# A change to a kernel

A Trainium2 kernel in raw Bass. Each change is traced through the code before it is run; then its result is given, and at the end why.

## The inputs

From the reference program:

~~~python
kernel_name = 'mk_metaformer_d1_conv_nchw256_r4_142b62'
_drawn_inputs = setup_inputs
def setup_inputs(seed: int=0):
    np.random.seed(seed)
    _w = jnp.asarray
    def _rec_inputs():
        import jax
        import jax.numpy as jnp
        _gk = jax.random.key(seed)
        x = -0.0003929 + 0.9999 * jax.random.normal(jax.random.fold_in(_gk, 1), (16, 64, 32, 32), jnp.float32)
        return x
    x = _rec_inputs()
    def _L0_conv_setup():
        import jax, jax.numpy as jnp
        import numpy as np
        from jax import lax
        DN = ('NCHW', 'OHWI', 'NCHW')
        key = jax.random.key(seed)
        k1, k2 = jax.random.split(key)
        N, C_IN, H, W, C_OUT, K = (16, 64, 32, 32, 64, 3)
        x = jax.random.normal(k1, (N, C_IN, H, W), dtype=jnp.float32)
        stdv = 1.0 / np.sqrt(C_IN * K * K)
        weight = jax.random.uniform(k2, (C_OUT, K, K, C_IN), dtype=jnp.float32, minval=-stdv, maxval=stdv)
        return {'x': x, 'weight': weight}
    _L0_conv_all = _L0_conv_setup()
    _L0_conv_in = {k: v for k, v in _L0_conv_all.items() if k in ('weight',)}
    del _L0_conv_all
    def _L0_ffn_setup():
        import math
        import jax, jax.numpy as jnp
        import numpy as np
        CAPACITY_FACTOR = 1.25
        TOP_K = 2
        LN_EPS = 1e-05
        def _layer_norm(x, gamma, beta):
            mu = jnp.mean(x, axis=-1, keepdims=True)
            var = jnp.var(x, axis=-1, keepdims=True)
            return (x - mu) * jax.lax.rsqrt(var + LN_EPS) * gamma + beta
        key = jax.random.key(seed)
        ks = jax.random.split(key, 4)
        B, S, D, F, E = (8, 1024, 64, 128, 8)
        x = jax.random.normal(ks[0], (B, S, D), dtype=jnp.float32)
        Wr = jax.random.normal(ks[1], (D, E), dtype=jnp.float32) / np.sqrt(D)
        br = jnp.zeros((E,), jnp.float32)
        W1 = jax.random.normal(ks[2], (E, D, F), dtype=jnp.float32) / np.sqrt(D)
        b1 = jnp.zeros((E, F), jnp.float32)
        W2 = jax.random.normal(ks[3], (E, F, D), dtype=jnp.float32) / np.sqrt(F)
        b2 = jnp.zeros((E, D), jnp.float32)
        gamma = jnp.ones((D,), jnp.float32)
        beta = jnp.zeros((D,), jnp.float32)
        return {'x': x, 'Wr': Wr, 'br': br, 'W1': W1, 'b1': b1, 'W2': W2, 'b2': b2, 'gamma': gamma, 'beta': beta}
    _L0_ffn_all = _L0_ffn_setup()
    _L0_ffn_in = {k: v for k, v in _L0_ffn_all.items() if k in ('Wr', 'br', 'W1', 'b1', 'W2', 'b2', 'gamma', 'beta')}
    del _L0_ffn_all
    return {'x': x, 'L0_conv_weight': _L0_conv_in['weight'], 'L0_ffn_Wr': _L0_ffn_in['Wr'], 'L0_ffn_br': _L0_ffn_in['br'], 'L0_ffn_W1': _L0_ffn_in['W1'], 'L0_ffn_b1': _L0_ffn_in['b1'], 'L0_ffn_W2': _L0_ffn_in['W2'], 'L0_ffn_b2': _L0_ffn_in['b2'], 'L0_ffn_gamma': _L0_ffn_in['gamma'], 'L0_ffn_beta': _L0_ffn_in['beta']}
def setup_inputs(seed=0):
    import zlib
    import numpy as np
    out = dict(_drawn_inputs(seed))
    spreads = {'L0_ffn_br': (0.0, 0.1),
     'L0_ffn_b1': (0.0, 0.8),
     'L0_ffn_b2': (0.0, 0.8),
     'L0_ffn_gamma': (1.0, 0.6),
     'L0_ffn_beta': (0.0, 0.8)}
    factors = {'L0_ffn_Wr': 8.0}
    for name, (base, spread) in spreads.items():
        noise = np.random.default_rng([zlib.crc32(name.encode()), seed]).standard_normal(out[name].shape)
        drawn = base * np.exp(spread * noise) if base else spread * noise
        out[name] = jnp.asarray(drawn.astype(out[name].dtype))
    for name, factor in factors.items():
        out[name] = (out[name] * factor).astype(out[name].dtype)
    return out
~~~

## The kernel

This version passes the check below.

~~~python
from contextlib import ExitStack
import numpy as np
import concourse.bass as bass
from concourse import mybir
N_IMG, CH, H, W = 16, 64, 32, 32
TOK = H * W
PAIRS = N_IMG // 2
EXPERTS, FFN = 8, 128
HALF = TOK // 2
ROWS_HALF = H // 2
PW = W + 2
PADDED = (H + 2) * PW
REGIONS = 2 * PADDED
QUARTER = TOK // 4
EPS_LN = 1e-5
CAPACITY = float(-(-N_IMG * TOK * 5 // (4 * EXPERTS)))
RSTD_SCALE = 128.0
W1_SCALE = 64.0
C_CENTER, C_SUM, C_IOTA8, C_PART, C_EYE, C_ONES = 0, 128, 160, 168, 169, 185
C_LOAD = C_ONES + 128
C32 = C_LOAD + 16
C_NEGMEAN, C_SPREAD, C_ID16 = 0, 128, 640
C16 = C_ID16 + 64
GROUP = [(0, 1), (2, 3), (4, 5), (6, 7)]
GROUPS = len(GROUP)
SQ_SLOTS = 3
GROUP += [(PAIRS + p,) for p in range(PAIRS)]
GROUP_OF = {n: g for g, members in enumerate(GROUP) for n in members}
VAR_AT = {2: 0, 4: 1}
SPREAD_EARLY = {4: 1}
SPREAD_AT = {3: (0,), 5: (2, 3)}
SPREAD_BANK = (5, 5, 5, 0, 5, 2, 5, 2)
EARLY = 4
FILL_START, FILL_CONV, FILL_SPREAD, FILL_UP, FILL_LAST = 7, 4, 17, (3, 6, 8), (6, 18)
MAGIC = float(0x5F3759DF)
ZERO_OF = [0, 1, 1, 1, 2, 2, 2, 2]
def constants():
    c = np.zeros((128, C32), np.float32)
    for b in (0, 64):
        c[b:b + 64, C_CENTER + b:C_CENTER + b + 64] = np.eye(64) - 1.0 / CH
        c[b:b + 64, C_SUM + b // 64] = 1.0 / CH
    c[:, C_IOTA8:C_IOTA8 + 8] = np.arange(8) - 8
    c[:, C_PART] = np.arange(128)
    c[0:16, C_EYE:C_EYE + 16] = np.eye(16)
    c[:, C_ONES:C_ONES + 128] = 1.0
    c[:, C_LOAD:C_LOAD + 16] = TOK / CAPACITY
    d = np.zeros((128, C16), np.float16)
    for b in (0, 64):
        d[b:b + 64, C_NEGMEAN + b:C_NEGMEAN + b + 64] = -1.0 / CH
    for j in range(4):
        for b in (0, 1):
            for part in (0, 2):
                d[32 * j + part + b, C_SPREAD + 128 * j + 64 * b:C_SPREAD + 128 * j + 64 * b + 64] = 1 / RSTD_SCALE
    d[0:64, C_ID16:C_ID16 + 64] = np.eye(64)
    return c, d
def metaformer(nc, x, conv_w, Wr, br, W1, b1, W2, b2, gamma, beta, const32, const16, out):
    F32, F16, I32, F8 = mybir.dt.float32, mybir.dt.float16, mybir.dt.int32, mybir.dt.float8e4
    ALU, ACT, AX = mybir.AluOpType, mybir.ActivationFunctionType, mybir.AxisListType
    LO, HI = slice(0, 64), slice(64, 128)
    IMG = (LO, HI)
    x_pairs = x.rearrange("(q b) c h w -> q (b c) (h w)", b=2)
    out_pairs = out.rearrange("(q b) c h w -> q (b c) (h w)", b=2)
    with ExitStack() as ctx:
        def sb(name, shape, dt=F32):
            return ctx.enter_context(nc.sbuf_tensor(name, shape, dt))
        def sem(name):
            return ctx.enter_context(nc.semaphore(name))
        xs = sb("xs", [128, PAIRS, TOK])
        us = sb("us", [128, PAIRS, TOK])
        conv16 = sb("conv16", [128, PAIRS, TOK], F16)
        split = sb("split", [128, PAIRS, 2, TOK], F16)
        signs = sb("signs", [128, PAIRS, REGIONS], F8)
        stack = sb("stack", [128, 3, 2, REGIONS], F8)
        zeros = sb("zeros", [128, HALF], F16)
        edge = sb("edge", [128, PADDED], F16)
        uh = sb("uh", [128, 2, TOK], F16)
        ul = sb("ul", [128, 2, TOK], F16)
        sq = sb("sq", [128, SQ_SLOTS, TOK])
        hid = signs[:].rearrange("q p n -> q (p n)").bitcast(F32)[:, 0:4 * TOK]\
            .rearrange("q (k b n) -> q k b n", k=2, b=2)
        var_t = sb("var_t", [128, HALF])
        stat = sb("stat", [128, 4, 16, 2])
        rstd_s = sb("rstd_s", [128, 16, 32], F16)
        rstd_t = sb("rstd_t", [128, 2, HALF], F16)
        c32 = sb("c32", [128, C32])
        c16 = sb("c16", [128, C16], F16)
        cw = sb("cw", [64, 3, 3, 64])
        cws = sb("cws", [64, 3, 3, 64], F16)
        cwp = sb("cwp", [64, 3, 64], F16)
        cwo = sb("cwo", [64, 2, 3, 2, 2, 64], F16)
        cwT = sb("cwT", [128, 2, 3, 2, 64], F16)
        w1f = sb("w1f", [128, EXPERTS, FFN])
        w1s = sb("w1s", [128, EXPERTS, 2, FFN], F16)
        w2f = sb("w2f", [128, EXPERTS, CH])
        w2m = sb("w2m", [128, EXPERTS])
        w2sel = sb("w2sel", [128, 2, 2, PAIRS, CH])
        b1f = sb("b1f", [EXPERTS, FFN])
        b2f = sb("b2f", [EXPERTS, CH])
        b2m = sb("b2m", [EXPERTS, 1])
        wr = sb("wr", [128, EXPERTS])
        brs = sb("brs", [N_IMG, EXPERTS])
        gam = sb("gam", [128, 1])
        bet = sb("bet", [128, 1])
        warm = sb("warm", [128, 1])
        usum = sb("usum", [128, PAIRS])
        ublk = sb("ublk", [128, 2, PAIRS])
        logit, expo, weight = (sb(n, [N_IMG, 2, EXPERTS]) for n in ("logit", "expo", "weight"))
        relief = sb("relief", [N_IMG, EXPERTS])
        neg_top = sb("neg_top", [N_IMG, 2])
        total = sb("total", [N_IMG, 3])
        inverse = sb("inverse", [N_IMG, 3])
        top8 = sb("top8", [N_IMG, 8])
        top8_at = sb("top8_at", [N_IMG, 8], mybir.dt.uint32)
        top_shifted = sb("top_shifted", [N_IMG, 2])
        top_exp = sb("top_exp", [N_IMG, 2])
        diag = sb("diag", [N_IMG, 2, 2, N_IMG])
        picks = sb("picks", [128, 2, N_IMG])
        offs = sb("offs", [1, 2, 32], I32)
        hot = sb("hot", [EXPERTS, 32])
        wden = sb("wden", [EXPERTS, 2, N_IMG])
        b1sel = sb("b1sel", [128, 32])
        b2sel = sb("b2sel", [128, PAIRS])
        ps = ctx.enter_context(nc.psum_tensor("ps", [128, 8, 512], F32))
        cen_ps = [(ps[:, b, :], ps[:, c, :]) for b, c in ((0, 1), (5, 6), (0, 1), (4, 7)) + ((0, 1),) * (PAIRS - 4)]
        conv_ps = [ps[:, b:b + 2, :] for b in (2,) * (PAIRS - 1) + (0,)]
        var_ps = ps[:, 4, :]
        spread_ps = [ps[:, b:b + 2, :] for b in SPREAD_BANK]
        misc_ps = ps[:, 7, :]
        picks_ps = (ps[:, 5, 0:32], ps[:, 6, 0:32])
        b1_ps = ps[:, 4, 0:32]
        b2_ps = ps[:, 7, 112:112 + PAIRS]
        hid_ps = (ps[:, 0:2, :], ps[:, 2:4, :])
        y_ps = ps[:, 5:7, :]
        def out_spread_ps(p, h):
            return ps[:, 7, :] if p < PAIRS - 2 else ps[:, 2 * (PAIRS - 1 - p) + h, :]
        s_x0 = [sem(f"x_half_loaded{h}") for h in range(2)]
        s_x = [sem(f"x_loaded{p}") for p in range(PAIRS)]
        s_c32 = sem("const32_loaded")
        s_c16c = sem("const16_loaded")
        s_cw = sem("conv_weights_loaded")
        s_w1 = sem("w1_loaded")
        s_w2 = sem("w2_loaded")
        s_w = sem("weights_loaded")
        s_zero = sem("zeroed")
        s_zero_v = sem("rstd_columns_zeroed")
        s_cw_sign = sem("conv_weight_signs")
        s_cw_prep = sem("conv_weight_steps")
        s_cw_ord = sem("conv_weights_ordered")
        s_cw_tr = sem("conv_weights_turned")
        s_cw_done = sem("conv_weights_ready")
        s_w1h = sem("w1_high")
        s_w1l = sem("w1_low")
        s_w2c = sem("w2_steps")
        s_cen = sem("centred")
        s_sign0 = sem("first_signs_done")
        s_sign = sem("signs_done")
        s_keep = sem("centred_kept")
        s_edge = sem("edge_products")
        s_prod0 = sem("first_products_done")
        s_prod = sem("products_done")
        s_stack = [sem(f"stacked{b}") for b in range(3)]
        s_conv = sem("conv_done")
        s_c16 = sem("conv16_done")
        s_cc = sem("conv_centred")
        s_xc = sem("residual_centred")
        s_sq = sem("squares_done")
        s_var = sem("variances_done")
        s_vt = sem("variances_turned")
        s_vc = sem("variances_compact")
        s_newton = sem("rstd_steps")
        s_high = sem("rstd_high_part")
        s_rh = sem("rstd_high")
        s_rl = sem("rstd_low")
        s_rt = sem("rstd_rows")
        s_sp = sem("rstd_spread")
        s_u = sem("tokens_done")
        s_uh = sem("token_high")
        s_ul = sem("token_low")
        s_split = [sem(f"token_split{p}") for p in range(PAIRS)]
        s_ublk = sem("token_sums")
        s_route_pe = sem("route_products")
        s_route = {n: sem(n) for n in (
            "logits", "shift1", "weights1", "relief", "scaled", "shift2", "shift3", "top", "inverse",
            "diagonals", "offsets", "picks", "hot", "dense", "biases")}
        s_route_act = sem("route_scalar_steps")
        s_res = sem("residual_done")
        s_w2s = sem("w2_selected")
        s_up = sem("up_projected")
        s_gelu = sem("hidden_done")
        s_down = sem("down_projected")
        s_z = sem("mixture_centred")
        s_zr = sem("normalised")
        s_sp2 = sem("rstd_spread2")
        s_o = sem("output_done")
        s_beta = sem("beta_added")
        s_o_pool = sem("output_done_by_pool")
        s_out = sem("output_stored")
        block = ctx.enter_context(nc.Block())
        def padded(ap):
            return ap.rearrange("q (r c) -> q r c", c=PW)
        @block.sync
        def _(sp):
            for h in range(2):
                at = slice(h * HALF, (h + 1) * HALF)
                sp.dma_start(xs[:, 0, at], x_pairs[0][:, at]).then_inc(s_x0[h], 16)
            for p in range(1, 4):
                sp.dma_start(xs[:, p, :], x_pairs[p]).then_inc(s_x[p], 16)
            def load_weights(p):
                if p == 1:
                    for b in range(2):
                        sp.dma_start(w1f[IMG[b], :, :], W1.rearrange("e d f -> d e f")).then_inc(s_w1, 16)
                elif p == 2:
                    sp.dma_start(w2f[:], W2.rearrange("e f d -> f e d")).then_inc(s_w2, 16)
                    sp.dma_start(b2f[:], b2).then_inc(s_w2, 16)
                elif p == 3:
                    sp.dma_start(b1f[:], b1).then_inc(s_w, 16)
                    sp.dma_start(brs[:], br.rearrange("(o e) -> o e", o=1).broadcast_to([N_IMG, EXPERTS]))\
                        .then_inc(s_w, 16)
                elif p in (4, 5):
                    b = IMG[p - 4]
                    sp.dma_start(wr[b, :], Wr).then_inc(s_w, 16)
                    sp.dma_start(gam[b, :], gamma.rearrange("(d o) -> d o", o=1)).then_inc(s_w, 16)
                    sp.dma_start(bet[b, :], beta.rearrange("(d o) -> d o", o=1)).then_inc(s_w, 16)
            def stack_signs(p, b):
                shifted = signs[IMG[b], p, 1:PADDED].rearrange("q (o n) -> q o n", o=1)\
                    .broadcast_to([64, 2, PADDED - 1])
                dst = stack[IMG[1 - b], p % 3, b, :].rearrange("q (o n) -> q o n", o=2)[:, :, 0:PADDED - 1]
                sp.dma_start(dst, shifted).then_inc(s_stack[p % 3], 16)
            def stack_own(p, b, regions):
                at = slice(PADDED * regions[0], PADDED * (regions[-1] + 1))
                sp.dma_start(stack[IMG[b], p % 3, b, at], signs[IMG[b], p, at]).then_inc(s_stack[p % 3], 16)
            def stack_pair(p):
                if p == 0:
                    sp.wait_ge(s_sign0, 2)
                    for b in range(2):
                        stack_signs(0, b)
                        stack_own(0, b, (0,))
                    sp.wait_ge(s_prod0, 1)
                    for b in range(2):
                        stack_own(0, b, (1,))
                    return
                sp.wait_ge(s_prod, p)
                if p >= 3:
                    sp.wait_ge(s_conv, 2 * (p - 2))
                for b in range(2):
                    stack_own(p, b, (0, 1))
                    stack_signs(p, b)
            def split_pair(p):
                sp.wait_ge(s_ul, p + 1)
                for b in range(2):
                    sp.dma_start(split[IMG[b], p, b, :], uh[IMG[b], p % 2, :]).then_inc(s_split[p], 16)
                    sp.dma_start(split[IMG[1 - b], p, b, :], ul[IMG[b], p % 2, :]).then_inc(s_split[p], 16)
            for p in range(PAIRS):
                stack_pair(p)
                if p + 4 < PAIRS:
                    sp.dma_start(xs[:, p + 4, :], x_pairs[p + 4]).then_inc(s_x[p + 4], 16)
                load_weights(p)
            for p in range(EARLY):
                split_pair(p)
            for p in range(PAIRS - 1):
                if p + EARLY < PAIRS:
                    split_pair(p + EARLY)
                if p < PAIRS - 3:
                    sp.wait_ge(s_o, p + 1)
                else:
                    sp.wait_ge(s_o_pool, p - (PAIRS - 3) + 1)
                sp.dma_start(out_pairs[p], xs[:, p, :]).then_inc(s_out, 16)
            for h in range(2):
                at = slice(h * HALF, (h + 1) * HALF)
                if h == 0:
                    sp.wait_ge(s_o_pool, 3)
                else:
                    sp.wait_ge(s_o, PAIRS - 3 + 1)
                sp.dma_start(out_pairs[PAIRS - 1][:, at], xs[:, PAIRS - 1, at]).then_inc(s_out, 16)
            sp.wait_ge(s_out, 16 * (PAIRS + 1))
        @block.tensor
        def _(pe):
            def centre(p, h):
                if p == 0:
                    pe.wait_ge(s_x0[h], 16)
                elif h == 0:
                    pe.wait_ge(s_x[p], 16)
                if p == 0 and h == 0:
                    pe.wait_ge(s_c32, 16)
                if p == 3 and h == 1:
                    pe.wait_ge(s_cw_done, 1)
                elif h == 0 and p in (2, 4):
                    pe.wait_ge(s_keep, p - 1)
                elif h == 0 and p > 4:
                    pe.wait_ge(s_keep, p)
                nc.tensor.matmul(cen_ps[p][h], c32[:, C_CENTER:C_CENTER + 128],
                                 xs[:, p, h * HALF:(h + 1) * HALF], start=True, stop=True).then_inc(s_cen, 1)
            def turn_conv_weights():
                pe.wait_ge(s_cw_ord, 6)
                pe.wait_ge(s_c16c, 16)
                tr = misc_ps[:, 0:384].bitcast(F16).rearrange("q (n o) -> q n o", o=64)
                n = 0
                for b in range(2):
                    for r in range(3):
                        for h in range(2):
                            mm = nc.tensor.transpose(tr[:, n, :], cwo[:, b, r, h, :, :].rearrange("o t i -> o (t i)"),
                                                     c16[0:64, C_ID16:C_ID16 + 64])
                            n += 1
                mm.then_inc(s_cw_tr, 1)
            def convolve(p, halves=(0, 1)):
                if 0 in halves:
                    pe.wait_ge(s_stack[p % 3], 64 * (p // 3 + 1) + (32 if p % 3 == 0 else 0))
                if p == 0:
                    pe.wait_ge(s_cw_done, 1)
                for h in halves:
                    if 1 <= p < PAIRS - 1:
                        pe.wait_ge(s_xc, 2 * (p - 1) + h + 1)
                    elif p == PAIRS - 1:
                        pe.wait_ge(s_u, 4)
                    for r in range(3):
                        for t in range(2):
                            for b in range(2):
                                rows = padded(stack[:, p % 3, b, t * PADDED:(t + 1) * PADDED])
                                at = ROWS_HALF * h + r
                                mm = nc.tensor.matmul(conv_ps[p][IMG[b], h, :], cwT[:, b, r, t, :],
                                                      rows[:, at:at + ROWS_HALF, t:t + W],
                                                      start=(r == 0 and t == 0), stop=(r == 2 and t == 1),
                                                      skip_group_check=True)
                    mm.then_inc(s_conv, 1)
            def centre_conv(p, h):
                pe.wait_ge(s_c16, 2 * p + h + 1)
                nc.tensor.matmul(conv_ps[p][:, h, :], c16[:, C_NEGMEAN:C_NEGMEAN + 128],
                                 conv16[:, p, h * HALF:(h + 1) * HALF], start=False, stop=True,
                                 skip_group_check=True).then_inc(s_cc, 1)
            def variances(g):
                pairs = len(GROUP[g])
                pe.wait_ge(s_sq, GROUP[g][-1] + 1 + (g == len(GROUP) - 1))
                if g == 0:
                    pe.wait_ge(s_keep, 4)
                else:
                    pe.wait_ge(s_vt, g)
                run = pairs * QUARTER
                for j in range(4):
                    at = j * run % TOK
                    runs = sq[:, GROUP[g][j * run // TOK] % SQ_SLOTS, at:at + run]
                    mm = nc.tensor.matmul(var_ps[32 * j:32 * j + 32, 0:run], c32[:, C_SUM:C_SUM + 32],
                                          runs, start=True, stop=True)
                mm.then_inc(s_var, 1)
            def spread(p):
                g = GROUP_OF[p]
                if p == GROUP[g][0]:
                    pe.wait_ge(s_rt, g + 1)
                if p == 0:
                    pe.wait_ge(s_keep, 2)
                elif p == 3:
                    pe.wait_ge(s_keep, PAIRS)
                elif p == 5:
                    pe.wait_ge(s_xc, 2 * (PAIRS - 1))
                else:
                    before = max(q for q in range(p) if SPREAD_BANK[q] == SPREAD_BANK[p])
                    pe.wait_ge(s_u, before + 1)
                for h in range(2):
                    if len(GROUP[g]) == 1:
                        for j in range(2):
                            q = 2 * h + j
                            mm = nc.tensor.matmul(spread_ps[p][:, h, j * QUARTER:(j + 1) * QUARTER],
                                                  c16[:, C_SPREAD + 128 * q:C_SPREAD + 128 * (q + 1)],
                                                  rstd_t[:, g % 2, 0:QUARTER], start=True, stop=True)
                    else:
                        q = 2 * (p - GROUP[g][0]) + h
                        mm = nc.tensor.matmul(spread_ps[p][:, h, :],
                                              c16[:, C_SPREAD + 128 * q:C_SPREAD + 128 * (q + 1)],
                                              rstd_t[:, g % 2, :], start=True, stop=True)
                mm.then_inc(s_sp, 1)
            def fill(n, bank=4):
                for i in range(n):
                    nc.tensor.matmul(ps[:, bank, :], zeros[:, 0:128], zeros[:], start=True, stop=True)
            pe.wait_ge(s_zero_v, 1)
            fill(FILL_START)
            for p in range(4):
                for h in range(2):
                    centre(p, h)
                if p == 0:
                    turn_conv_weights()
            fill(FILL_CONV, 2)
            for p in range(PAIRS - 2):
                convolve(p)
                if p in SPREAD_EARLY:
                    spread(SPREAD_EARLY[p])
                if p + 4 < PAIRS:
                    centre(p + 4, 0)
                centre_conv(p, 0)
                centre_conv(p, 1)
                if p + 4 < PAIRS:
                    centre(p + 4, 1)
                for q in SPREAD_AT.get(p, ()):
                    spread(q)
                if p in VAR_AT:
                    variances(VAR_AT[p])
            convolve(6, (0,))
            variances(2)
            convolve(6, (1,))
            centre_conv(6, 0)
            convolve(7, (0,))
            centre_conv(6, 1)
            convolve(7, (1,))
            centre_conv(7, 0)
            centre_conv(7, 1)
            spread(4)
            spread(5)
            variances(GROUPS - 1)
            fill(FILL_SPREAD, 0)
            spread(6)
            spread(7)
            fill(FILL_UP[2], 0)
            pe.wait_ge(s_ublk, 3)
            pe.wait_ge(s_w, 16 * 8)
            nc.tensor.matmul(misc_ps[0:N_IMG, 0:8], ublk[:].rearrange("q b n -> q (b n)"), wr[:],
                             start=True, stop=True).then_inc(s_route_pe, 1)
            fill(FILL_UP[0], 0)
            pe.wait_ge(s_route["weights1"], 1)
            nc.tensor.matmul(misc_ps[0:N_IMG, 8:16], c32[0:N_IMG, C_LOAD:C_LOAD + N_IMG], weight[:, 0, :],
                             start=True, stop=True).then_inc(s_route_pe, 1)
            fill(FILL_UP[1], 0)
            def picks_everywhere(i):
                pe.wait_ge(s_route["diagonals"], 2 - i)
                nc.tensor.matmul(picks_ps[i], c32[0:N_IMG, C_ONES:C_ONES + 128],
                                 diag[:, i, :, :].rearrange("q k n -> q (k n)"), start=True,
                                 stop=True).then_inc(s_route_pe, 1)
            picks_everywhere(1)
            def chosen_b1():
                pe.wait_ge(s_route["hot"], 1)
                nc.tensor.matmul(b1_ps, b1f[:], hot[:], start=True, stop=True).then_inc(s_route_pe, 1)
            def chosen_b2():
                pe.wait_ge(s_route["dense"], 2)
                for b in range(2):
                    mm = nc.tensor.matmul(b2_ps[IMG[b], :], b2f[:], wden[:, 0, b * PAIRS:(b + 1) * PAIRS],
                                          start=True, stop=True)
                mm.then_inc(s_route_pe, 1)
            def up(p, k, b):
                u = 2 * (2 * p + k) + b
                e = pe.value_load(offs[0:1, 0, k * 16 + b * PAIRS + p:k * 16 + b * PAIRS + p + 1],
                                  min_val=0, max_val=(EXPERTS - 1) * 2 * FFN)
                if k == 0:
                    pe.wait_ge(s_split[p], 64)
                if u >= 2:
                    pe.wait_ge(s_gelu, u - 1)
                table = w1s[:].rearrange("q e s f -> q (e s f)")
                for h in range(2):
                    for part in range(2):
                        mm = nc.tensor.matmul(hid_ps[b][:, h, :], table[:, bass.ds(e + part * FFN, FFN)],
                                              split[:, p, b, h * HALF:(h + 1) * HALF],
                                              start=(part == 0), stop=(part == 1))
                mm.then_inc(s_up, 1)
            def down(p, k, halves=(0, 1)):
                if 0 in halves:
                    pe.wait_ge(s_gelu, 2 * (2 * p + k) + 2)
                    pe.wait_ge(s_w2s, 4 * p + 2 * k + 2)
                    if k == 0 and p >= 1:
                        pe.wait_ge(s_z, p)
                for h in halves:
                    for b in range(2):
                        mm = nc.tensor.matmul(y_ps[IMG[b], h, :], w2sel[:, k, b, p, :],
                                              hid[:, k, b, h * HALF:(h + 1) * HALF],
                                              start=(k == 0), stop=(k == 1), skip_group_check=True)
                    mm.then_inc(s_down, 1)
            def spread_out(p, h):
                if h == 0:
                    pe.wait_ge(s_rt, GROUPS + p + 1)
                if p == 0 and h == 0:
                    pe.wait_ge(s_route["biases"], 2)
                if 1 <= p + h and p < PAIRS - 2:
                    pe.wait_ge(s_zr, 2 * p + h)
                to = out_spread_ps(p, h)
                for j in range(2):
                    q = 2 * h + j
                    mm = nc.tensor.matmul(to[:, j * QUARTER:(j + 1) * QUARTER],
                                          c16[:, C_SPREAD + 128 * q:C_SPREAD + 128 * (q + 1)],
                                          rstd_t[:, (GROUPS + p) % 2, 0:QUARTER],
                                          start=True, stop=True)
                mm.then_inc(s_sp2, 1)
            pe.wait_ge(s_w1l, 1)
            pe.wait_ge(s_route["offsets"], 1)
            last = PAIRS - 1
            for p in range(PAIRS):
                up(p, 0, 0)
                if p == 0:
                    chosen_b1()
                    picks_everywhere(0)
                up(p, 0, 1)
                if p == 0:
                    chosen_b2()
                if p >= 1:
                    down(p - 1, 1)
                up(p, 1, 0)
                if p >= 2:
                    spread_out(p - 2, 0)
                up(p, 1, 1)
                if p >= 2:
                    spread_out(p - 2, 1)
                if p < last:
                    down(p, 0)
                if 1 <= p < last:
                    variances(GROUPS + p - 1)
            down(last, 0, (0,))
            variances(GROUPS + last - 1)
            down(last, 0, (1,))
            down(last, 1)
            fill(FILL_LAST[0], 0)
            variances(GROUPS + last)
            for h in range(2):
                spread_out(last - 1, h)
            fill(FILL_LAST[1], 0)
            for h in range(2):
                spread_out(last, h)
        @block.scalar
        def _(act):
            act.dma_start(c32[:], const32).then_inc(s_c32, 16)
            act.dma_start(cw[:], conv_w).then_inc(s_cw, 16)
            act.dma_start(c16[:], const16).then_inc(s_c16c, 16)
            act.wait_ge(s_cw, 16)
            nc.scalar.activation(cws[:], cw[:], ACT.Sign).then_inc(s_cw_sign, 1)
            def centred_parts(p):
                if p != 3:
                    at = (0, 1) if p != 1 else (5, 6)
                    return [(slice(0, H), slice(0, TOK), ps[:, at[0]:at[1] + 1, :].rearrange("q h n -> q (h n)"))]
                return [(slice(h * ROWS_HALF, (h + 1) * ROWS_HALF), slice(h * HALF, (h + 1) * HALF), cen_ps[p][h])
                        for h in range(2)]
            def signs_of(p):
                act.wait_ge(s_zero, 1 + ZERO_OF[p])
                grid = padded(signs[:, p, 0:PADDED])[:, 1:1 + H, 1:1 + W]
                if p == 0:
                    for h in range(2):
                        act.wait_ge(s_cen, h + 1)
                        nc.scalar.activation(grid[:, h * ROWS_HALF:(h + 1) * ROWS_HALF, :],
                                             cen_ps[p][h].rearrange("q (r c) -> q r c", c=W), ACT.Sign,
                                             saturate=False).then_inc(s_sign0, 1)
                else:
                    act.wait_ge(s_cen, 2 * p + 2)
                    for rows, cols, centred in centred_parts(p):
                        sign = nc.scalar.activation(grid[:, rows, :], centred.rearrange("q (r c) -> q r c", c=W),
                                                    ACT.Sign, saturate=False)
                    sign.then_inc(s_sign, 1)
                for rows, cols, centred in centred_parts(p):
                    keep = nc.scalar.activation(us[:, p, cols], centred, ACT.Copy)
                keep.then_inc(s_keep, 1)
            def keep_conv(p, halves=(0, 1)):
                for h in halves:
                    act.wait_ge(s_conv, 2 * p + h + 1)
                    nc.scalar.activation(conv16[:, p, h * HALF:(h + 1) * HALF], conv_ps[p][:, h, :],
                                         ACT.Copy).then_inc(s_c16, 1)
            def square(n, h=None):
                if n < PAIRS:
                    act.wait_ge(s_xc, 2 * n + 2)
                else:
                    act.wait_ge(s_z, n - PAIRS + (h or 0) + 1)
                if n >= SQ_SLOTS and not h:
                    act.wait_ge(s_var, GROUP_OF[n - SQ_SLOTS] + 1)
                at = slice(0, TOK) if h is None else slice(h * HALF, (h + 1) * HALF)
                nc.scalar.activation(sq[:, n % SQ_SLOTS, at], us[:, n % PAIRS, at], ACT.Square).then_inc(s_sq, 1)
            def token_high(p):
                act.wait_ge(s_u, p + 1)
                if p >= 2:
                    act.wait_ge(s_split[p - 2], 64)
                nc.scalar.activation(uh[:, p % 2, :], us[:, p, :], ACT.Copy).then_inc(s_uh, 1)
            for p in range(4):
                signs_of(p)
            for p in range(PAIRS - 1):
                if p >= 1:
                    square(p - 1)
                keep_conv(p)
                if p + 4 < PAIRS:
                    signs_of(p + 4)
                if p == 1:
                    act.wait_ge(s_w1, 32)
                    nc.scalar.activation(w1s[:, :, 0, :], w1f[:], ACT.Copy, scale=W1_SCALE).then_inc(s_w1h, 1)
                elif p in (4, 5):
                    token_high(p - 4)
            keep_conv(PAIRS - 1)
            square(PAIRS - 2)
            square(PAIRS - 1)
            for p in range(2, EARLY):
                token_high(p)
            for n, (source, result, shift) in enumerate(((logit[:, 0, :], expo[:, 0, :], neg_top[:, 0:1]),
                                                         (logit[:, 1, :], expo[:, 1, :], neg_top[:, 1:2]),
                                                         (top_shifted[:], top_exp[:], 0.0))):
                act.wait_ge(s_route[f"shift{n + 1}"], 1)
                nc.scalar.activation(result, source, ACT.Exp, bias=shift,
                                     accum_out=total[:, n:n + 1]).then_inc(s_route_act, 1)
            nc.scalar.activation(warm[:], c32[:, C_ONES:C_ONES + 1], ACT.Gelu)
            def gelu(p, k, b):
                u = 2 * (2 * p + k) + b
                act.wait_ge(s_up, u + 1)
                if u == 0:
                    act.wait_ge(s_route["biases"], 1)
                if p >= 1:
                    act.wait_ge(s_down, 4 * (p - 1) + 2 * k + 2)
                col = k * 16 + b * PAIRS + p
                nc.scalar.activation(hid[:, k, b, :], hid_ps[b].rearrange("q h n -> q (h n)"), ACT.Gelu,
                                     bias=b1sel[:, col:col + 1], scale=1 / W1_SCALE).then_inc(s_gelu, 1)
            for p in range(PAIRS):
                gelu(p, 0, 0)
                gelu(p, 0, 1)
                gelu(p, 1, 0)
                if p >= 1:
                    square(PAIRS + p - 1)
                gelu(p, 1, 1)
                if 1 <= p <= PAIRS - EARLY:
                    token_high(p + EARLY - 1)
                elif p > PAIRS - EARLY:
                    act.wait_ge(s_res, p + 1)
                    nc.scalar.activation(xs[:, p, :], xs[:, p, :], ACT.Identity, bias=bet[:]).then_inc(s_beta, 1)
            for h in range(2):
                square(2 * PAIRS - 1, h)
        @block.gpsimd
        def _(pool):
            words = signs[:].rearrange("q p n -> q (p n)").bitcast(F32)
            zw = REGIONS // 4
            nc.gpsimd.memset(words[:, 0:zw], 0.0).then_inc(s_zero, 1)
            nc.gpsimd.memset(words[:, zw:4 * zw], 0.0).then_inc(s_zero, 1)
            nc.gpsimd.memset(words[:, 4 * zw:], 0.0).then_inc(s_zero, 1)
            def product(p):
                if p >= 3:
                    pool.wait_ge(s_sign, p)
                    pool.wait_ge(s_prod, p - 1)
                    nc.gpsimd.tensor_tensor(out=edge[:, 1:PADDED - 1], in0=signs[:, p, 0:PADDED - 2],
                                            in1=signs[:, p, 2:PADDED], op=ALU.mult).then_inc(s_edge, 1)
                pool.wait_ge(s_edge, p + 1)
                nc.gpsimd.tensor_tensor(out=signs[:, p, PADDED + 1:2 * PADDED - 1], in0=edge[:, 1:PADDED - 1],
                                        in1=signs[:, p, 1:PADDED - 1], op=ALU.mult, saturate=False).then_inc(s_prod, 1)
            def token_low(p):
                pool.wait_ge(s_uh, p + 1)
                nc.gpsimd.tensor_tensor(out=ul[:, p % 2, :], in0=us[:, p, :], in1=uh[:, p % 2, :],
                                        op=ALU.subtract).then_inc(s_ul, 1)
            pool.wait_ge(s_zero, 3)
            for p in range(1, 3):
                product(p)
            for p in range(3, PAIRS):
                product(p)
            for p in range(EARLY):
                token_low(p)
            table = w2f[:].rearrange("q e d -> q (e d)")
            def select_w2(p):
                for k in range(2):
                    for b in range(2):
                        col = k * 16 + b * PAIRS + p
                        e = pool.value_load(offs[0:1, 1, col:col + 1], min_val=0, max_val=(EXPERTS - 1) * CH)
                        nc.gpsimd.tensor_tensor(out=w2sel[:, k, b, p, :], in0=table[:, bass.ds(e, CH)],
                                                in1=picks[:, k, b * PAIRS + p:b * PAIRS + p + 1].broadcast_to([128, CH]),
                                                op=ALU.mult).then_inc(s_w2s, 1)
            pool.wait_ge(s_route["offsets"], 2)
            pool.wait_ge(s_route["picks"], 1)
            pool.wait_ge(s_w2c, 4)
            select_w2(0)
            for p in range(PAIRS):
                if p + 1 < PAIRS:
                    select_w2(p + 1)
                nc.gpsimd.tensor_tensor(out=xs[:, p, :], in0=xs[:, p, :], in1=conv16[:, p, :],
                                        op=ALU.add).then_inc(s_res, 1)
                if 1 <= p <= PAIRS - EARLY:
                    token_low(p + EARLY - 1)
            def output(p, at=slice(0, TOK), half=2):
                pool.wait_ge(s_zr, 2 * p + half)
                pool.wait_ge(s_beta, p - (PAIRS - 3) + 1)
                nc.gpsimd.tensor_tensor(out=xs[:, p, at], in0=us[:, p, at], in1=xs[:, p, at],
                                        op=ALU.add).then_inc(s_o_pool, 1)
            output(PAIRS - 3)
            output(PAIRS - 2)
            output(PAIRS - 1, slice(0, HALF), 1)
        @block.vector
        def _(dve):
            nc.vector.memset(zeros[:], 0.0).then_inc(s_zero_v, 1)
            nc.vector.memset(rstd_s[:], 0.0).then_inc(s_zero_v, 1)
            nc.vector.memset(ublk[:], 0.0).then_inc(s_ublk, 1)
            def edges(p):
                if p == 0:
                    dve.wait_ge(s_sign0, 2)
                else:
                    dve.wait_ge(s_sign, p)
                if p == 1:
                    dve.wait_ge(s_prod0, 1)
                elif p >= 2:
                    dve.wait_ge(s_prod, p - 1)
                nc.vector.tensor_tensor(out=edge[:, 1:PADDED - 1], in0=signs[:, p, 0:PADDED - 2],
                                        in1=signs[:, p, 2:PADDED], op=ALU.mult).then_inc(s_edge, 1)
            def order_conv_weights():
                dve.wait_ge(s_cw_sign, 1)
                nc.vector.tensor_tensor(out=cwp[:], in0=cws[:, :, 0, :], in1=cws[:, :, 1, :], op=ALU.mult).then_inc(s_cw_prep, 1)
                dve.wait_ge(s_cw_prep, 1)
                nc.vector.scalar_tensor_tensor(out=cwo[:, 0, :, 1, 0, :], in0=cwp[:], scalar=-0.5, in1=cws[:, :, 2, :],
                                               op0=ALU.mult, op1=ALU.mult).then_inc(s_cw_ord, 1)
                nc.vector.scalar_tensor_tensor(out=cwo[:, 1, :, 1, 1, :], in0=cwp[:], scalar=-0.5, in1=cws[:, :, 2, :],
                                               op0=ALU.mult, op1=ALU.mult).then_inc(s_cw_ord, 1)
                nc.vector.tensor_scalar(cwo[:, 0, :, 0, :, :], cws[:, :, 0:2, :], 0.5, None, ALU.mult).then_inc(s_cw_ord, 1)
                for t in range(2):
                    i = nc.vector.tensor_scalar(cwo[:, 1, :, 0, t, :], cws[:, :, 1 - t, :], 0.5, None, ALU.mult)
                    if t == 1:
                        i.then_inc(s_cw_ord, 1)
                nc.vector.tensor_scalar(cwo[:, 0, :, 1, 1, :], cws[:, :, 2, :], 0.5, None, ALU.mult).then_inc(s_cw_ord, 1)
                nc.vector.tensor_scalar(cwo[:, 1, :, 1, 0, :], cws[:, :, 2, :], 0.5, None, ALU.mult).then_inc(s_cw_ord, 1)
            def expert_weights():
                dve.wait_ge(s_w1h, 1)
                nc.vector.scalar_tensor_tensor(out=w1s[:, :, 1, :], in0=w1f[:], scalar=W1_SCALE, in1=w1s[:, :, 0, :],
                                               op0=ALU.mult, op1=ALU.subtract).then_inc(s_w1l, 1)
                dve.wait_ge(s_w2, 32)
                nc.vector.tensor_reduce(w2m[:], w2f[:], AX.X, ALU.add).then_inc(s_w2c, 1)
                nc.vector.tensor_reduce(b2m[:], b2f[:], AX.X, ALU.add).then_inc(s_w2c, 1)
                dve.wait_ge(s_w2c, 2)
                mean = w2m[:].rearrange("q (e o) -> q e o", o=1).broadcast_to([128, EXPERTS, CH])
                nc.vector.scalar_tensor_tensor(out=w2f[:], in0=mean, scalar=-1.0 / CH, in1=w2f[:],
                                               op0=ALU.mult, op1=ALU.add).then_inc(s_w2c, 1)
                nc.vector.scalar_tensor_tensor(out=b2f[:], in0=b2m[:].broadcast_to([EXPERTS, CH]), scalar=-1.0 / CH,
                                               in1=b2f[:], op0=ALU.mult, op1=ALU.add).then_inc(s_w2c, 1)
            steps = [0]
            def step(i):
                steps[0] += 1
                i.then_inc(s_newton, 1)
                dve.wait_ge(s_newton, steps[0])
            def views(g):
                return (stat[:, i, 0:8 * len(GROUP[g]), :] for i in range(4))
            def estimate(g):
                V, run = nc.vector, len(GROUP[g]) * QUARTER
                v, y, a, b = views(g)
                dve.wait_ge(s_var, g + 1)
                V.transpose(var_t[:, 0:run], var_ps[:, 0:run]).then_inc(s_vt, 1)
                dve.wait_ge(s_vt, g + 1)
                step(V.tensor_scalar(v, var_t[:, 0:run].rearrange("q (a c) -> q a c", c=32)[:, :, 0:2],
                                     RSTD_SCALE ** -2, EPS_LN * RSTD_SCALE ** -2, ALU.mult, ALU.add))
                step(V.tensor_scalar(y.bitcast(I32), v.bitcast(I32), -0.5, MAGIC, ALU.mult, ALU.add))
                step(V.tensor_tensor(out=a, in0=y, in1=y, op=ALU.mult))
                step(V.tensor_tensor(out=a, in0=a, in1=v, op=ALU.mult))
                step(V.tensor_scalar(b, a, 0.375, -1.25, ALU.mult, ALU.add))
                step(V.tensor_tensor(out=b, in0=b, in1=a, op=ALU.mult))
                step(V.scalar_tensor_tensor(out=y, in0=b, scalar=1.875, in1=y, op0=ALU.add, op1=ALU.mult))
            def refine(g):
                V, n = nc.vector, 8 * len(GROUP[g])
                v, y, a, b = views(g)
                step(V.tensor_tensor(out=a, in0=y, in1=y, op=ALU.mult))
                step(V.scalar_tensor_tensor(out=a, in0=a, scalar=-0.5, in1=v, op0=ALU.mult, op1=ALU.mult))
                if g == 0:
                    dve.wait_ge(s_zero_v, 2)
                V.scalar_tensor_tensor(out=rstd_s[:, 0:n, 0:2], in0=a, scalar=1.5, in1=y, op0=ALU.add,
                                       op1=ALU.mult).then_inc(s_high, 1)
                step(V.scalar_tensor_tensor(out=b, in0=a, scalar=1.5, in1=y, op0=ALU.add, op1=ALU.mult))
                dve.wait_ge(s_high, g + 1)
                step(V.tensor_tensor(out=rstd_s[:, 0:n, 2:4], in0=b, in1=rstd_s[:, 0:n, 0:2], op=ALU.subtract))
                if 2 <= g <= GROUPS + 1:
                    dve.wait_ge(s_sp, GROUP[g - 2][-1] + 1)
                elif g > GROUPS + 1:
                    dve.wait_ge(s_sp2, 2 * (g - 1 - GROUPS))
                V.transpose(rstd_t[:, g % 2, 0:32 * n],
                            rstd_s[:, 0:n, :].rearrange("q a c -> q (a c)")).then_inc(s_rt, 1)
            def inverse_deviations(g):
                estimate(g)
                refine(g)
            def residual(p):
                for h in range(2):
                    half = us[:, p, h * HALF:(h + 1) * HALF]
                    dve.wait_ge(s_cc, 2 * p + h + 1)
                    nc.vector.tensor_tensor(out=half, in0=half, in1=conv_ps[p][:, h, :], op=ALU.add).then_inc(s_xc, 1)
            def tokens(p):
                dve.wait_ge(s_sp, p + 1)
                nc.vector.scalar_tensor_tensor(out=us[:, p, :], in0=us[:, p, :], scalar=1.0,
                                               in1=spread_ps[p].rearrange("q h n -> q (h n)"), op0=ALU.mult, op1=ALU.mult,
                                               accum_out=usum[:, p:p + 1]).then_inc(s_u, 1)
            order_conv_weights()
            edges(0)
            dve.wait_ge(s_edge, 1)
            nc.vector.tensor_tensor(out=signs[:, 0, PADDED + 1:2 * PADDED - 1], in0=edge[:, 1:PADDED - 1],
                                    in1=signs[:, 0, 1:PADDED - 1], op=ALU.mult, saturate=False).then_inc(s_prod0, 1)
            dve.wait_ge(s_cw_tr, 1)
            nc.vector.tensor_copy(cwT[:].rearrange("q b r t o -> q (b r t o)"),
                                  misc_ps[:, 0:384].bitcast(F16)).then_inc(s_cw_done, 1)
            for p in range(1, 3):
                edges(p)
            for p in range(PAIRS):
                if p == PAIRS - 2:
                    inverse_deviations(2)
                if p in SPREAD_EARLY:
                    tokens(SPREAD_EARLY[p])
                residual(p)
                for q in SPREAD_AT.get(p, ()):
                    tokens(q)
                if p in VAR_AT and p < PAIRS - 2:
                    inverse_deviations(VAR_AT[p])
                if p == 1:
                    expert_weights()
            tokens(4)
            tokens(5)
            inverse_deviations(GROUPS - 1)
            tokens(6)
            tokens(7)
            dve.wait_ge(s_u, PAIRS)
            dve.wait_ge(s_ublk, 1)
            nc.vector.tensor_copy(ublk[LO, 0, :], usum[LO, :]).then_inc(s_ublk, 1)
            nc.vector.tensor_copy(ublk[HI, 1, :], usum[HI, :]).then_inc(s_ublk, 1)
            V = nc.vector
            def then(name, i, value=1):
                i.then_inc(s_route[name], 1)
                dve.wait_ge(s_route[name], value)
            dve.wait_ge(s_route_pe, 1)
            then("logits", V.scalar_tensor_tensor(out=logit[:, 0, :], in0=misc_ps[0:16, 0:8], scalar=1.0 / TOK,
                                                  in1=brs[:], op0=ALU.mult, op1=ALU.add))
            V.tensor_reduce(neg_top[:, 0:1], logit[:, 0, :], AX.X, ALU.max, negate=True).then_inc(s_route["shift1"], 1)
            dve.wait_ge(s_route_act, 1)
            then("inverse", V.reciprocal(inverse[:, 0:1], total[:, 0:1]), 1)
            V.tensor_scalar(weight[:, 0, :], expo[:, 0, :], inverse[:, 0:1], None,
                            ALU.mult).then_inc(s_route["weights1"], 1)
            dve.wait_ge(s_route_pe, 2)
            then("relief", V.reciprocal(relief[:], misc_ps[0:16, 8:16]))
            then("scaled", V.scalar_tensor_tensor(out=logit[:, 1, :], in0=relief[:], scalar=1.0, in1=weight[:, 0, :],
                                                  op0=ALU.min, op1=ALU.mult))
            V.tensor_reduce(neg_top[:, 1:2], logit[:, 1, :], AX.X, ALU.max, negate=True).then_inc(s_route["shift2"], 1)
            dve.wait_ge(s_route_act, 2)
            V.max(top8[:], expo[:, 1, :]).then_inc(s_route["top"], 1)
            V.reciprocal(inverse[:, 1:2], total[:, 1:2]).then_inc(s_route["inverse"], 1)
            dve.wait_ge(s_route["top"], 1)
            V.max_index(top8_at[:], top8[:], expo[:, 1, :]).then_inc(s_route["top"], 1)
            dve.wait_ge(s_route["inverse"], 2)
            V.tensor_scalar(top_shifted[:], top8[:, 0:2], top8[:, 0:1], inverse[:, 1:2], ALU.subtract,
                            ALU.mult).then_inc(s_route["shift3"], 1)
            dve.wait_ge(s_route["top"], 2)
            eye = c32[0:16, C_EYE:C_EYE + 16].rearrange("q (o n) -> q o n", o=1).broadcast_to([16, 2, 16])
            V.tensor_tensor(out=diag[:, 1, :, :], in0=eye,
                            in1=top8_at[:, 0:2].rearrange("q (k o) -> q k o", o=1).broadcast_to([16, 2, 16]),
                            op=ALU.mult).then_inc(s_route["diagonals"], 1)
            dve.wait_ge(s_route_act, 3)
            then("inverse", V.reciprocal(inverse[:, 2:3], total[:, 2:3]), 3)
            V.scalar_tensor_tensor(out=diag[:, 0, :, :], in0=eye, scalar=inverse[:, 2:3],
                                   in1=top_exp[:].rearrange("q (k o) -> q k o", o=1).broadcast_to([16, 2, 16]),
                                   op0=ALU.mult, op1=ALU.mult).then_inc(s_route["diagonals"], 1)
            dve.wait_ge(s_route_pe, 3)
            V.tensor_scalar(offs[0:1, 0, :], picks_ps[1][0:1, :], float(2 * FFN), None,
                            ALU.mult).then_inc(s_route["offsets"], 1)
            V.tensor_scalar(hot[:], picks_ps[1][0:8, :], c32[0:8, C_PART:C_PART + 1], None,
                            ALU.is_equal).then_inc(s_route["hot"], 1)
            V.tensor_scalar(offs[0:1, 1, :], picks_ps[1][0:1, :], float(CH), None,
                            ALU.mult).then_inc(s_route["offsets"], 1)
            dve.wait_ge(s_route_pe, 4)
            V.tensor_copy(b1sel[:], b1_ps).then_inc(s_route["biases"], 1)
            dve.wait_ge(s_route_pe, 5)
            then("picks", V.tensor_copy(picks[:].rearrange("q k n -> q (k n)"), picks_ps[0]))
            dve.wait_ge(s_route["hot"], 1)
            then("dense", V.tensor_tensor(out=wden[:].rearrange("q k n -> q (k n)"), in0=hot[:],
                                          in1=picks[0:8, :, :].rearrange("q k n -> q (k n)"), op=ALU.mult))
            then("dense", V.tensor_tensor(out=wden[:, 0, :], in0=wden[:, 0, :], in1=wden[:, 1, :], op=ALU.add), 2)
            dve.wait_ge(s_route_pe, 6)
            then("biases", V.tensor_copy(b2sel[:], b2_ps), 2)
            def mixture(p, h=None):
                at = slice(0, TOK) if h is None else slice(h * HALF, (h + 1) * HALF)
                dve.wait_ge(s_down, 4 * p + 4 - (h == 0))
                nc.vector.scalar_tensor_tensor(out=us[:, p, at], in0=y_ps.rearrange("q h n -> q (h n)")[:, at],
                                               scalar=b2sel[:, p:p + 1], in1=us[:, p, at],
                                               op0=ALU.add, op1=ALU.add).then_inc(s_z, 1)
            def normalise(p, h):
                dve.wait_ge(s_sp2, 2 * p + h + 1)
                half = us[:, p, h * HALF:(h + 1) * HALF]
                spread = out_spread_ps(p, h)
                nc.vector.scalar_tensor_tensor(out=half, in0=half, scalar=gam[:], in1=spread,
                                               op0=ALU.mult, op1=ALU.mult).then_inc(s_zr, 1)
            def output(p, h=None):
                at = slice(0, TOK) if h is None else slice(h * HALF, (h + 1) * HALF)
                dve.wait_ge(s_zr, 2 * p + 2 - (h == 0))
                dve.wait_ge(s_res, p + 1)
                if p < PAIRS - 3:
                    nc.vector.scalar_tensor_tensor(out=xs[:, p, at], in0=us[:, p, at], scalar=bet[:],
                                                   in1=xs[:, p, at], op0=ALU.add, op1=ALU.add).then_inc(s_o, 1)
                else:
                    dve.wait_ge(s_beta, p - (PAIRS - 3) + 1)
                    nc.vector.tensor_tensor(out=xs[:, p, at], in0=us[:, p, at], in1=xs[:, p, at],
                                            op=ALU.add).then_inc(s_o, 1)
            last = PAIRS - 1
            for p in range(PAIRS):
                if p >= 1:
                    mixture(p - 1)
                if p >= 2:
                    normalise(p - 2, 0)
                    normalise(p - 2, 1)
                    if p < last:
                        output(p - 2)
                if 1 <= p < last:
                    inverse_deviations(GROUPS + p - 1)
            estimate(GROUPS + last - 1)
            for h in range(2):
                mixture(last, h)
            refine(GROUPS + last - 1)
            estimate(GROUPS + last)
            for h in range(2):
                normalise(last - 1, h)
            refine(GROUPS + last)
            for h in range(2):
                normalise(last, h)
            output(last, 1)
_INS = ["x", "L0_conv_weight", "L0_ffn_Wr", "L0_ffn_br", "L0_ffn_W1", "L0_ffn_b1", "L0_ffn_W2", "L0_ffn_b2",
        "L0_ffn_gamma", "L0_ffn_beta"]
def kernel(**inputs):
    import concourse.bacc as _bacc
    from concourse import mybir as _mybir
    from concourse.bass_utils import run_bass_kernel_spmd as _run
    nc = _bacc.Bacc("TRN2", target_bir_lowering=False, num_devices=1)
    arrays, args = {}, []
    c32, c16 = constants()
    for name, a in [(n, np.ascontiguousarray(inputs[n])) for n in _INS] + [("const32", c32), ("const16", c16)]:
        arrays[f"in_{name}"] = a
        args.append(nc.dram_tensor(f"in_{name}", a.shape, _mybir.dt.from_np(a.dtype), kind="ExternalInput").ap())
    args.append(nc.dram_tensor("out_0", (N_IMG, CH, H, W), _mybir.dt.float32, kind="ExternalOutput").ap())
    metaformer(nc, *args)
    return _run(nc, [arrays], core_ids=[0]).results[0]["out_0"]
~~~

## The check

Each version is built for the chip and then run in the instruction-level simulator with its race detector on. The run must end, and the outputs must be finite and agree with the reference within bounds. A version can fail by a data race, a semaphore race, a deadlock, NaN or inf, wrong values, a read of memory that it has not written, or a refusal by the build. The simulator fills memory that was never written with NaN and refuses most reads of bytes that still belong to an earlier tile. The race detector takes semaphore waits and drains, with what follows from them, as order. Queue order serves between TensorE's matmuls and transposes, except in the row-tile case below; on another engine it does not order a compute instruction's write after an earlier compute instruction's read, whatever the distance. It also counts as data races, when nothing orders them, two engines on one PSUM bank and 32-partition quadrant, reads included; two matmuls from different row tiles of one tiling mode into one bank and quadrant; and two Pool instructions in which different Q7 cores both read or both write the same 16 partitions, the cores being counted from each operand's start partition. A wait on an engine's compute instruction covers its earlier compute instructions. Most reads of SBUF or PSUM bytes last written under another tensor's name are refused, padding included.

## Change 1, to the kernel above

~~~diff
--- before.py
+++ after.py
@@ -132,7 +132,7 @@
         hid_ps = (ps[:, 0:2, :], ps[:, 2:4, :])
         y_ps = ps[:, 5:7, :]
         def out_spread_ps(p, h):
-            return ps[:, 7, :] if p < PAIRS - 2 else ps[:, 2 * (PAIRS - 1 - p) + h, :]
+            return ps[:, 4 + 3 * (1 - h), :] if p < PAIRS - 2 else ps[:, 2 * (PAIRS - 1 - p) + h, :]
         s_x0 = [sem(f"x_half_loaded{h}") for h in range(2)]
         s_x = [sem(f"x_loaded{p}") for p in range(PAIRS)]
         s_c32 = sem("const32_loaded")
@@ -334,6 +334,8 @@
                     pe.wait_ge(s_keep, 4)
                 else:
                     pe.wait_ge(s_vt, g)
+                if GROUPS + 1 < g < GROUPS + PAIRS - 1:
+                    pe.wait_ge(s_zr, 2 * (g - GROUPS - 1))
                 run = pairs * QUARTER
                 for j in range(4):
                     at = j * run % TOK
@@ -464,8 +466,8 @@
                     pe.wait_ge(s_rt, GROUPS + p + 1)
                 if p == 0 and h == 0:
                     pe.wait_ge(s_route["biases"], 2)
-                if 1 <= p + h and p < PAIRS - 2:
-                    pe.wait_ge(s_zr, 2 * p + h)
+                if h == 0 and 1 <= p < PAIRS - 2:
+                    pe.wait_ge(s_zr, 2 * p - 1)
                 to = out_spread_ps(p, h)
                 for j in range(2):
                     q = 2 * h + j
~~~

### Trace

1. Hunks in order.
 - `out_spread_ps`: for p < 6, h=0 stays in `ps` bank 7 (4 + 3*1), while h=1 moves from bank 7 to bank 4 (4 + 0). Pairs 6 and 7 keep banks 2,3 and 0,1.
 - `variances(g)`: a new PE wait on `s_zr` for `GROUPS + 1 < g < GROUPS + PAIRS - 1`, with value 2*(g - GROUPS - 1).
 - `spread_out(p, h)`: the `s_zr` wait, formerly 2p+h for both halves, becomes one wait at h=0, for 1 <= p < 6, with value 2p-1.

2. Constants. `GROUPS = len(GROUP)` runs while GROUP has four entries, so GROUPS = 4; the list then grows to 12. The new wait applies for 5 < g < 11: g=6 waits 2, g=7 waits 4, g=8 waits 6, g=9 waits 8, g=10 waits 10. Groups 4, 5 and 11 get none.

3. Who else uses bank 4 in this phase? `var_ps = ps[:, 4, :]` is written by `variances` (columns 0:256, four 32-partition strips) and read by `V.transpose(var_t[:, 0:run], var_ps[:, 0:run])`. `b1_ps` is also in bank 4; `spread_out(0, 0)` waits `s_route["biases"]` at 2, which follows the copy of `b1_ps`. That user is finished before the first spread.

4. Does `spread_out(p, 1)` overwrite variances not yet read? It follows `spread_out(p, 0)`, which waits `s_rt` >= 5+p. That is `refine(p+4)`, after the transpose of group p+4 on VectorE. The last variances issued before it, in PE trip p+1, are group GROUPS+(p+1)-1 = p+4. For p=0: group 4, `s_rt` >= 5. For p=5: group 9, `s_rt` >= 10. The pairs agree, so this direction is ordered.

5. Does the lowered wait in `spread_out` expose earlier normalise reads? Bank 7, pair p, h=0 needs `normalise(p-1, 0)`, whose increment is number 2p-1; the wait matches (p=1: 1, p=5: 9). Bank 4, h=1 needs `normalise(p-1, 1)`, number 2p. The wait does not reach it, but `s_rt` >= p+5 comes from VectorE trip p+1, where `normalise(p-1, 1)` precedes `inverse_deviations(p+4)`; a wait on an engine's compute instruction covers its earlier compute instructions. That hunk closes.

6. Opposite direction: can `variances` overwrite bank 4 before `normalise(p, 1)` reads the spread? PE trip 2 issues `spread_out(0, 0)`, `up(2, 1, 1)`, `spread_out(0, 1)` into bank 4, `down(2, 0)`, then `variances(GROUPS + 2 - 1)`, which is g=5. By step 2, g=5 has no new wait.

7. Its other waits. `s_sq` >= GROUP[5][-1]+1 = 10: ScalarE `square(9)` waits `s_z` >= 2, that is `mixture(1)`. `s_vt` >= 5: the transpose in `estimate(4)`, VectorE trip 1. VectorE trip 2 runs `mixture(1)`, `normalise(0, 0)`, `normalise(0, 1)`, `output(0)`, `inverse_deviations(5)`. Both waits are therefore met before `normalise(0, 1)`.

8. Does something between the two supply the order? `down(2, 0)` waits `s_gelu` >= 10, `s_w2s` >= 10 and `s_z` >= 2. The gelus hang on `s_up` and `s_down`; the selections on the routing, and Pool reaches its `s_zr` waits only in its late outputs. None follows from `s_zr` = 2. So `variances(5)` writes bank 4, columns 0:256 on all 128 partitions, unordered with the read of `ps[:, 4, :]` in `normalise(0, 1)`. The Trainium skill's PSUM page says the hardware does not arbitrate a TensorE write against a VectorE read of one bank and quadrant; here the bytes overlap too.

9. Middle and last trips. Trip 3: `spread_out(1, 1)` needs increment 4, while `variances(6)` waits for 2. After the loop: `spread_out(5, 1)` needs 12, while `variances(10)` waits 10; its `s_sq` and `s_vt` are supplied by `mixture(6)` and `estimate(9)`, before `normalise(5, 1)`. The wait is one pair short throughout.

10. Could the new waits hang? g=6 needs `normalise(0, 1)`, g=10 needs `normalise(4, 1)`; each is fed by spreads issued earlier on PE. No cycle. Operands are unchanged in kind: fp32 matmul output within one bank, and one PSUM input per VectorE instruction.

11. Weighing: the missing order is structural, present on every schedule from group 5 on. Wrong values may also follow, since a late normalise would read variances instead of the spread, but the race detector should meet the unordered pair first. Forecast: a data race on PSUM bank 4 between `variances(5)` and `normalise(0, 1)`.

Verdict before the run: it fails with a data race (chance of passing: 3 in 100).

### Result

The version failed with a data race.

~~~text
PsumBankConflict: PSUM bank conflict (core 0): PE WRITE(ps) and the earlier DVE READ(ps) both use PSUM bank 4, partitions 0-31, and nothing orders them: the earlier instruction is DVE instruction #143 and engine PE is only synchronized with DVE instructions through #141.
Prior Instruction I-2650 : DVE TensorScalarPtr wait:S[rstd_spread2]>=2 out=[dt.float32@us_set+512:[[8192, 128], [1, 512]]] in=[dt.float32@us_set+512:[[8192, 128], [1, 512]], dt.float32@gam_set:[[1, 128], [1, 1]], dt.float32@ps_set+2048:[[4096, 128], [1, 512]]] op0=AluOpType.mult reverse0=False op1=AluOpType.mult reverse1=False apply_transpose=False is_tensor_scalar_addr=False is_scalar_tensor_tensor=True is_tensor_tensor_scan=False negate_second_output=False  update:S[normalised]++1
Current Instruction I-927 :  PE Matmult wait:S[variances_turned]>=5 out=[dt.float32@ps_set+2048:[[4096, 32], [1, 256]]] in=[dt.float32@sq_set:[[3072, 128], [1, 256]], dt.float32@c32_set+128:[[329, 128], [1, 32]]] start_tensor_calc=True stop_tensor_calc=True tile_size=(128, 32) tile_position=(0, 0) 
~~~

## Trying a fix

Steps 6 to 9 found it: I-2650, `rstd_spread2` >= 2, is `normalise(0, 1)` reading bank 4 (DVE #143); I-927, `variances_turned` >= 5, is `variances(5)`, synchronized only through #141. Group g needs `s_zr` >= 2*(g - GROUPS), starting at g=5.

~~~diff
--- before.py
+++ after.py
@@ -335,6 +335,6 @@
                 else:
                     pe.wait_ge(s_vt, g)
-                if GROUPS + 1 < g < GROUPS + PAIRS - 1:
-                    pe.wait_ge(s_zr, 2 * (g - GROUPS - 1))
+                if GROUPS < g < GROUPS + PAIRS - 1:
+                    pe.wait_ge(s_zr, 2 * (g - GROUPS))
                 run = pairs * QUARTER
                 for j in range(4):
~~~

Groups 5 to 10 now wait for 2, 4, 6, 8, 10 and 12, exactly `normalise(g - 5, 1)`, the last bank 4 reader. The new risk is a deadlock, but each such normalise needs only spreads and `down(g - 4, 1)`, all issued earlier on PE; for g=10 that is `down(6, 1)` and `spread_out(5, 1)`. Group 11 inherits the order from group 10. The lowered bank 7 wait still matches its reader, so a second fault is unlikely. Chance of passing: 94 in 100.

The patched version passed the check.

The pass confirms that this wait supplies the missing order; the patched version was not run on a chip. The patch cures the fault and adds no order beyond the bank's last reader. It gives up the overlap of each `variances` with that normalise. No hunk was tested alone. "needs only spreads" is too narrow: from g=6 on, `output(g - 6)`, with its wait on `s_res`, also comes first on VectorE.

## Why change 1 failed

The deciding rule is the checker's bank rule: two engines on one PSUM bank and quadrant need order. The Trainium skill's PSUM page agrees that the hardware does not arbitrate them. Before the change both output spreads of pairs 0 to 5 sat in bank 7, apart from `var_ps`. A chip could raise a collision or lose spread values that are overwritten early.

The trace in hindsight. Steps 6 to 8 decided it, and the deciding steps hold: g=5 lacks the new wait, and the other waits reach only `mixture(1)` and `estimate(4)`.

Step 9's later shortfalls never showed in a run of their own; the patched version removes them together with the first. Its pass also settles, for the simulator, step 10's question of a hang, since that run ended with waits on `s_zr` one pair higher than those of change 1. Wrong values, named as possible in step 11, were not observed, since the race detector stopped the failing run.

To carry over. When a PSUM result moves into a bank that another producer reuses, check for each reuse, the first included, that the producer is ordered after the last reader of the moved result, by its own wait or by what follows from other waits. Count both loops' trips and the semaphore's increments.
